# A change to a kernel

A Trainium2 kernel in raw Bass. Each change is traced through the code before it is run; then its result is given, and at the end why.

## The inputs

The reference program's inputs, by name, type and shape:

~~~text
L0_attn_x: float32 [4, 512, 256]
L0_attn_W_K: float32 [16, 128, 256]
L0_attn_W_Q: float32 [16, 128, 256]
L0_attn_W_V: float32 [16, 128, 256]
L0_attn_W_O: float32 [256, 2048]
L0_ffn_weight: float32 [256, 256]
L0_ffn_bias: float32 [256]
L1_attn_in_proj_w: float32 [256, 8512]
L1_attn_conv_w: float32 [4352, 4]
L1_attn_conv_b: float32 [4352]
L1_attn_dt_bias: float32 [64]
L1_attn_A_log: float32 [64]
L1_attn_D_param: float32 [64]
L1_attn_norm_w: float32 [4096]
L1_attn_out_proj_w: float32 [4096, 256]
L1_ffn_gate_w: float32 [704, 256]
L1_ffn_up_w: float32 [704, 256]
L1_ffn_down_w: float32 [256, 704]
L1_ffn_gate_s: float32 [704]
L1_ffn_up_s: float32 [704]
L1_ffn_down_s: float32 [256]
~~~

## The kernel

This version passes the check below. Parts that the changes do not touch are left out, as marked.

~~~python
from contextlib import ExitStack
import concourse.bass as bass
from concourse import mybir
F32 = mybir.dt.float32
BF16 = mybir.dt.bfloat16
F32R = mybir.dt.float32r
ALU = mybir.AluOpType
ACT = mybir.ActivationFunctionType
AX_X = mybir.AxisListType.X
P = 128
EPS = 1e-5
TAPS = 4
def two_layers(nc, x, wqkv, wo_t, w0, b0, w_pair, w_out, w_bc, w_dt, conv_par, dt_bias, a_log,
# ... lines 14 to 16 left out
    NT = S // P
    KT = D // P
    NPAIR = w_pair.shape[0]
# ... lines 20 to 25 left out
    W = NT * P
# ... lines 27 to 30 left out
    with ExitStack() as ctx:
        def sb(name, shape, dt=F32):
            return ctx.enter_context(nc.sbuf_tensor(name, shape, dt))
        def sem(name):
            return ctx.enter_context(nc.semaphore(name))
        bank = [ctx.enter_context(nc.psum_tensor(f"bank{i}", [P, 512], F32)) for i in range(8)]
        ident = sb("ident", [P, P])
        ident_bf = sb("ident_bf", [P, P], BF16)
        causal_bf = sb("causal_bf", [P, P], BF16)
        upto = sb("upto", [P, P])
        after = sb("after", [P, P])
# ... lines 42 to 83 left out
        mix = shared[:, 0:n_mix].rearrange("p (a h w) -> p a h w", a=2, h=2)
# ... lines 85 to 92 left out
        xs = place[:, 0:2 * W].rearrange("p (a w) -> p a w", a=2)
# ... lines 94 to 109 left out
        cb = sb("cb", [P, NT, P])
# ... lines 111 to 151 left out
        s_exp_done = sem("exp_done")
# ... lines 153 to 173 left out
        s_tap1 = sem("tap1")
        s_tap2 = sem("tap2")
        s_taps_done = sem("taps_done")
        s_conv_tanh = sem("conv_tanh")
        s_conv_silu = sem("conv_silu")
        s_b_turned = sem("b_turned")
        s_b_ev = sem("b_ev")
        s_cb_done = sem("cb_done")
        s_cb_ev = sem("cb_ev")
        s_dec_done = sem("dec_done")
        s_dec_ready = sem("dec_ready")
        s_xc_done = sem("xc_done")
        s_gate_tanh = sem("gate_tanh")
        s_gate_ready = sem("gate_ready")
        s_mix_exp0 = sem("mix_exp0")
        s_mix_exp1 = sem("mix_exp1")
        s_mix_ready = sem("mix_ready")
        s_carried = sem("carried")
        s_x_turned = sem("x_turned")
        s_xdt_ready = sem("xdt_ready")
        s_xw_ready = sem("xw_ready")
        s_state_done = sem("state_done")
        s_state_ev = sem("state_ev")
        s_grow_ev = sem("grow_ev")
        s_off_done = sem("off_done")
        s_off_scaled = sem("off_scaled")
        s_base_done = sem("base_done")
        s_diag_done = sem("diag_done")
# ... lines 202 to 212 left out
        s_ffn_silu = sem("ffn_silu")
        s_ffn_hid = sem("ffn_hid")
        s_ffn_out = sem("ffn_out")
        s_res_ready = sem("res_ready")
        s_y_done = sem("y_done")
# ... lines 218 to 223 left out
        s_out_ready = sem("out_ready")
        s_q_hi = sem("q_hi")
        s_k_hi = sem("k_hi")
        s_v_hi = sem("v_hi")
        s_pt_a_hi = sem("pt_a_hi")
        s_pt_b_hi = sem("pt_b_hi")
        s_pt_c_hi = sem("pt_c_hi")
        s_cum_done = sem("cum_done")
        s_cum_ev = sem("cum_ev")
        s_cum_hi = sem("cum_hi")
        s_cum_split = sem("cum_split")
        s_cum_turned = sem("cum_turned")
# ... lines 236 to 243 stand in the diff
        s_w_in1 = sem("w_in1")
        s_out_in0 = sem("out_in0")
# ... lines 246 to 255 stand in the diff
            return bank[bk][:].rearrange("p (t a e) -> p a t e", t=NT // 2, a=2)
        block = ctx.enter_context(nc.Block())
        FFN_BANKS = ((3, 4), (5, 7))
        N_EARLY, N_LATE = 8, 9
        NCONST = 8
        @block.sync
        def _(sp):
            early = [
                (w0_sb[:], w0), (conv_sb[:], conv_par), (exp_a[:], a_log.unsqueeze(0).to_broadcast([P, MH])),
                (gs_sb[:], gate_s), (us_sb[:], up_s), (ds_bc[:], down_s.unsqueeze(0).to_broadcast([P, D])),
                (dw_sb[:, 0:FT - 1, :], down_t[0:(FT - 1) * P, :].rearrange("(f p) d -> p f d", p=P)),
                (dw_sb[0:FR, FT - 1, :], down_t[(FT - 1) * P:F, :]),
            ]
            late = [
                (b0_bc[:], b0.unsqueeze(0).to_broadcast([P, D])), (wo_sb[:], wo_t), (wbc_sb[:], w_bc), (wdt_sb[:], w_dt),
                (dtb_bc[:], dt_bias.unsqueeze(0).to_broadcast([P, MH])), (d_sb[:], d_col), (norm_sb[:], norm_col),
# ... lines 272 to 283 left out
            def out_load(b, n, par):
                sp.wait_ge(s_out_ready, b * NPAIR + n + 1)
                sp.dma_start(raw_out[:, par, :], w_out[bass.ds(n, 1), :, :].rearrange("h p d -> p (h d)")).then_inc(out_in[par], 16)
            def sequence(b, last):
# ... lines 288 to 302 left out
                sp.wait_ge(s_y_done, b + 2)
# ... lines 304 to 316 left out
        def _(pool):
            for free, n in POOL_CREDITS:
                pool.sem_inc(free, n)
            pool.memset(ident[:], 0.0).then_inc(s_consts, 1)
            pool.memset(upto[:], 1.0).then_inc(s_consts, 1)
            pool.memset(after[:], 1.0).then_inc(s_consts, 1)
            pool.memset(ones[:], 1.0).then_inc(s_consts, 1)
            pool.memset(causal_bf[:], 0.0).then_inc(s_consts, 1)
            pool.memset(minus_half[:], -0.5).then_inc(s_consts, 1)
            pool.memset(ident_bf[:], 0.0).then_inc(s_consts, 1)
            pool.wait_ge(s_consts, 7)
            for t in (ident, ident_bf):
                pool.affine_select(out=t[:], in_=t[:], compare_op=ALU.not_equal, fill=1.0, base=0,
                                   pattern=[[-1, P]], channel_multiplier=1)
            pool.affine_select(out=upto[:], in_=upto[:], compare_op=ALU.is_ge, fill=0.0, base=0,
                               pattern=[[1, P]], channel_multiplier=-1)
            pool.affine_select(out=after[:], in_=after[:], compare_op=ALU.is_ge, fill=0.0, base=-1,
                               pattern=[[-1, P]], channel_multiplier=1)
            pool.affine_select(out=causal_bf[:], in_=causal_bf[:], compare_op=ALU.is_ge, fill=-1e10, base=0,
                               pattern=[[-1, P]], channel_multiplier=1).then_inc(s_consts, 1)
            def rstd_of(g, t0, t1):
                pool.wait_ge(s_ln_var, g + 1)
                pool.tensor_tensor(rstd[:, t0:t1], var_eps[:, t0:t1], minus_half[:, t0:t1], ALU.pow).then_inc(s_ln_rstd, 1)
            def split_low(slot, par, width):
                pool.wait_ge(s_w_hi, slot + 1)
                pool.tensor_tensor(w_r_flat[par][1][:, 0:width], raw[:, par, 0:width],
# ... lines 343 to 349 stand in the diff
                                   dec[:, 0:NT - 1, bass.ds(n * 2, 2)].unsqueeze(3).to_broadcast([P, NT - 1, 2, HD]),
                                   ALU.mult).then_inc(s_xw_ready, 1)
            def carry_states(b, n):
                N = b * NPAIR + n
                pool.wait_ge(s_state_ev, N + 2)
                for c in range(1, NT - 1):
                    if c > 1:
                        pool.wait_ge(s_carried, N * 4 + c * 2 - 2)
                    pool.tensor_tensor(carry[:].rearrange("p (h q) -> p h q", h=2),
                                       state[:, c - 1, :].rearrange("p (h q) -> p h q", h=2),
                                       dec[:, NT - 2 + c, bass.ds(n * 2, 2)].unsqueeze(2).to_broadcast([P, 2, HD]),
                                       ALU.mult).then_inc(s_carried, 1)
                    pool.wait_ge(s_carried, N * 4 + c * 2 - 1)
                    pool.tensor_tensor(state[:, c, :], state[:, c, :], carry[:], ALU.add).then_inc(s_carried, 1)
            def pick_heads(b, n, par):
                pool.tensor_tensor(pick[:, par, :], ident[:, bass.ds(n * 2, 2)], ident[:, bass.ds(n * 2 + MH, 2)],
# ... lines 366 to 369 left out
            def add_squares(b, n):
                N = b * NPAIR + n
                pool.wait_ge(s_squared, N + 2)
                pool.wait_ge(s_summed, N + b + 1)
                pool.tensor_tensor(sumsq[:], sumsq[:], square, ALU.add).then_inc(s_summed, 1)
            def normalised(b, first=False):
                rstd_of(b * 3, 0, NT)
                if not first:
                    x_bias(b)
            def x_bias(b):
                pool.wait_ge(s_late, 16 * N_LATE)
                pool.wait_ge(s_ln_xn, b * 3 + 1)
                pool.tensor_tensor(x_sb[:], x_sb[:], b0_bc[:].unsqueeze(1).to_broadcast([P, NT, D]), ALU.add).then_inc(s_x_bias, 1)
# ... lines 383 to 386 left out
            def sequence(b, last):
                with pool.Fori(1, NH // 2) as i:
                    for par in range(2):
                        split_low(b * SLOTS + i * 2 + par, par, 3 * D)
                pool.wait_ge(s_ss_done, b + 1)
                rstd_of(b * 3 + 1, 0, NT - 1)
                pool.memset(sumsq[:], 0.0).then_inc(s_summed, 1)
                rstd_of(b * 3 + 2, NT - 1, NT)
                pick_heads(b, 0, 0)
                pick_heads(b, 1, 1)
                xn_low(b * 2 + 1)
                split_low(b * SLOTS + NH, 0, 2 * D)
# ... lines 399 to 405 stand in the diff
                        split_low(b * SLOTS + NH + n + 2, par, 2 * D)
                    elif not last:
# ... lines 408 to 425 stand in the diff
                pool.tensor_tensor(rms[:], ms_eps[:], minus_half[:], ALU.pow).then_inc(s_rms_ready, 1)
            normalised(0, first=True)
            xn_low(0)
            for h in range(2):
                split_low(h, h, 3 * D)
            x_bias(0)
            with pool.Fori(0, NB - 1) as b:
                sequence(b, False)
            sequence(NB - 1, True)
        @block.tensor
        def _(pe):
            for free, n in PE_CREDITS:
                pe.sem_inc(free, n)
            mm = pe.matmul
            def mm3(out, w, m, start, stop, **kw):
                for i, (a, b) in enumerate(((0, 1), (1, 0), (0, 0))):
                    ins = mm(out, lhsT=w(a), rhs=m(b), start=(start and i == 0), stop=(stop and i == 2), **kw)
                return ins
            pe.wait_ge(s_consts, NCONST)
            def turn_norm(g, tiles, banks):
                pe.wait_ge(s_ln_xn, g + 1)
                for d in range(KT):
                    for t in tiles:
                        ins = pe.transpose(bank[banks[d]][:, t * P:(t + 1) * P], xn[:, t, d * P:(d + 1) * P], ident[:])
# ... lines 450 to 472 left out
            def score(b, h, par):
# ... lines 474 to 476 left out
                pe.wait_ge(s_exp_done, N + 1)
                for q, bk, at in ((3, 2, 0), (2, 3, 0), (0, 3, 384), (1, 4, 0)):
                    w = (q + 1) * P
                    mm3(bank[bk][:, at:at + w], lambda i: q_r[:, i, q * P:(q + 1) * P], lambda i: k_r[:, i, 0:w], True, True)
                    mm(bank[bk][:, at + w - P:at + w], lhsT=ident_bf[:], rhs=causal_bf[:], start=False, stop=True,
                       skip_group_check=True).then_inc(s_scores_done, 1)
            def turn_probs(b, h, par):
                N = b * NH + h
                pe.wait_ge(s_norm_done, N + 1)
                pe.wait_ge(s_y_done, b + 1)
# ... lines 487 to 489 left out
                for q in range(NT):
                    ins = pe.transpose(bank[5][:, q * P:(q + 1) * P], prob[:, par, P_AT[q]:P_AT[q] + P], ident[:])
                ins.then_inc(s_turned_a, 1)
                pe.wait_ge(s_pt_b, N + 1)
                for k, q in ((1, 1), (1, 2), (1, 3), (3, 3)):
                    at = PT_AT[k] - PT_AT[1] + (q - k) * P
                    ins = pe.transpose(bank[6][:, at:at + P], prob[:, par, P_AT[q] + k * P:P_AT[q] + (k + 1) * P], ident[:])
                ins.then_inc(s_turned_b, 1)
                pe.wait_ge(s_z_ev, N + 1)
                for q in (2, 3):
                    ins = pe.transpose(bank[7][:, (q - 2) * P:(q - 1) * P], prob[:, par, P_AT[q] + 2 * P:P_AT[q] + 3 * P], ident[:])
                ins.then_inc(s_turned_c, 1)
            def weigh_values(b, h, par):
# ... lines 503 to 507 left out
                for k in range(NT):
                    ins = mm3(bank[7][:, k * P:W], lambda i: v_r[:, par, i, k, :], lambda i: prob_r[:, i, PT_AT[k]:PT_AT[k] + W - k * P],
                              k == 0, True, skip_group_check=True)
# ... lines 511 to 513 left out
            def out_heads(t, heads):
                for h in heads:
                    mm(bank[t][:, 0:D], lhsT=z_t[:, h, t * P:(t + 1) * P], rhs=wo_sb[:, h, :], start=(h == 0), stop=False)
            def attention_out(b):
                for t, first in ((2, 0), (0, NH - 2), (1, NH - 2), (3, 0)):
                    out_heads(t, range(first, NH - 2))
                    pe.wait_ge(s_z_ev, (b + 1) * NH + 1)
                    out_heads(t, range(NH - 2, NH))
                    for k in range(KT):
                        ins = mm(bank[t][:, 0:D], lhsT=xn_t[:, k, t * P:(t + 1) * P], rhs=w0_t[:, k, :],
                                 start=False, stop=(k == KT - 1))
                    ins.then_inc(s_attn_out, 1)
            def ffn_hidden(b, f):
                m = P if f < FT - 1 else FR
                pe.wait_ge(s_ffn_hid, b * FT + f + 1)
                for w, bk, done in ((gw_sb, FFN_BANKS[f % 2][0], s_ffn_gate), (uw_sb, FFN_BANKS[f % 2][1], s_ffn_up)):
                    for k in range(KT):
                        ins = mm(bank[bk][0:m, :], lhsT=w[:, k, f * P:f * P + m], rhs=xn_t[:, k, :], start=(k == 0), stop=(k == KT - 1))
                    ins.then_inc(done, 1)
            def ffn_down(b):
                pe.wait_ge(s_ffn_hid, (b + 1) * FT + 2)
                for t in range(NT):
                    for f in range(FT):
                        m = P if f < FT - 1 else FR
                        ins = mm(out_tile(FFN_BANKS[1], t), lhsT=f_hid[0:m, f, t * P:(t + 1) * P], rhs=dw_sb[0:m, f, :],
                                 start=(f == 0), stop=(f == FT - 1))
                ins.then_inc(s_ffn_out, 1)
            def mamba_start(b):
                for t in range(NT):
                    for k in range(KT):
                        ins = mm(bank[2][:, t * MH:(t + 1) * MH], lhsT=xn_t[:, k, t * P:(t + 1) * P], rhs=wdt_sb[:, k, :],
                                 start=(k == 0), stop=(k == KT - 1))
                ins.then_inc(s_dt_done, 1)
                for i in range(2):
                    for k in range(KT):
                        ins = mm(bank[i][:], lhsT=wbc_sb[:, k, i * P:(i + 1) * P], rhs=xn_t[:, k, :], start=(k == 0), stop=(k == KT - 1))
# ... lines 550 to 552 left out
                for i, (part, c) in enumerate([(after, c) for c in range(NT - 1)] + [(ones, c) for c in range(1, NT - 1)]):
                    ins = mm(bank[2][:, i * MH:(i + 1) * MH], lhsT=part[:], rhs=da[:, c, 0, :], start=True, stop=True)
                ins.then_inc(s_dec_done, 1)
                for t in range(NT):
                    ins = mm(bank[6][:, t * P:(t + 1) * P], lhsT=da[:, t, :, :].rearrange("p a h -> p (a h)"), rhs=upto[:],
# ... lines 558 to 560 left out
                pe.wait_ge(s_conv_silu, b * (NPAIR + 2) + 3)
                for t in range(NT):
                    ins = pe.transpose(bank[0][:, t * P:(t + 1) * P], b_t[:, t * P:(t + 1) * P], ident[:])
                ins.then_inc(s_b_turned, 1)
                for t in range(NT):
                    ins = mm(bank[1][:, t * P:(t + 1) * P], lhsT=b_t[:, t * P:(t + 1) * P], rhs=c_t[:, t * P:(t + 1) * P],
# ... lines 567 to 570 left out
                for t in range(NT):
                    ins = pe.transpose(bank[6][:, t * P:(t + 1) * P], cum[:, t * P:(t + 1) * P], ident[:])
                ins.then_inc(s_cum_turned, 1)
                ffn_hidden(b, 2)
                pe.wait_ge(s_xn_lo, (b * 2 + 2) * KT)
                pe.wait_ge(s_cb_ev, b + 1)
                project_x(b, 0, 0)
                ffn_hidden(b, 3)
                ffn_hidden(b, 4)
                ffn_hidden(b, 5)
                pe.wait_ge(s_b_ev, b + 1)
                project_gate(b, 0, 0)
                pe.wait_ge(s_dec_ready, b + 1)
                pe.wait_ge(s_cum_neg_ready, b + 1)
# ... lines 585 to 591 stand in the diff
                pe.wait_ge(s_taps_done, N + b * 2 + 2)
# ... lines 593 to 619 stand in the diff
                pe.wait_ge(s_xw_ready, N + 1)
                pe.wait_ge(s_off_scaled, N + 1)
                for c in range(NT - 1):
                    ins = mm(bank[2][:, c * P:(c + 1) * P], lhsT=b_sb[:, c, :], rhs=x_w[:, c, :], start=True, stop=True)
                ins.then_inc(s_state_done, 1)
            def off_block(b, n, par):
                N = b * NPAIR + n
                pe.wait_ge(s_carried, (N + 1) * 4)
                for c in range(1, NT):
                    ins = mm(bank[2][:, (c - 1) * P:c * P], lhsT=state[:, c - 1, :], rhs=c_t[:, c * P:(c + 1) * P], start=True, stop=True)
# ... lines 630 to 637 stand in the diff
                        ins = mm(bank[5][h * HD:(h + 1) * HD, c * P:(c + 1) * P], lhsT=x_dt[:, par, c, h * HD:(h + 1) * HD],
                                 rhs=mix[:, par, h, c * P:(c + 1) * P], start=True, stop=True)
                ins.then_inc(s_diag_done, 1)
            def project_out(b, n, par, first, last):
                N = b * NPAIR + n
                pe.wait_ge(s_hid_split, N + 2)
                pe.wait_ge(s_out_ready, N + 3)
                for t in range(NT):
                    ins = mm3(out_tile((6, 7), t), lambda i: hid_r[:, par, i, t * P:(t + 1) * P], lambda i: wo_r[:, par, i, :],
                              first and t % 2 == 0, last, skip_group_check=True)
                ins.then_inc(s_projected, 1)
            def first_qk(b):
                project_qk(b, 0, 0, lows=b * 2 * KT)
            def sequence(b, last):
                def head(h, par, more):
                    if more:
# ... lines 654 to 657 left out
                    if more:
                        score(b, h + 1, 1 - par)
                    weigh_values(b, h, par)
                    if more and par == 1:
# ... lines 662 to 672 left out
                out_heads(1, range(NH - 2))
                weigh_values(b, NH - 1, 1)
                attention_out(b)
                turn_norm(b * 3 + 1, range(NT - 1), (0, 1))
                turn_norm(b * 3 + 2, (NT - 1,), (0, 1)).then_inc(s_ln_turned, 1)
                pe.wait_ge(s_ln_xnt, b * 2 + 2)
                pe.wait_ge(s_xnt_half, b * 2 + 2)
                mamba_start(b)
                pe.wait_ge(s_res_ready, b + 1)
                if not last:
                    turn_norm(b * 3 + 3, range(NT), (6, 7)).then_inc(s_ln_turned, 1)
# ... lines 684 to 704 stand in the diff
                pair(1, 1, True, before=1)
                if not last:
                    pe.wait_ge(s_ln_xnt, b * 2 + 3)
                    pe.wait_ge(s_xnt_half, b * 2 + 3)
                pair(2, 0, True)
                pair(3, 1, True)
                with pe.Fori(2, NPAIR // 2 - 1) as i:
                    for par in range(2):
                        pair(i * 2 + par, par, True)
                pair(NPAIR - 2, 0, True)
                pair(NPAIR - 1, 1, False)
# ... lines 716 to 726 left out
                for t in range(NT):
                    ins = mm(bank[5][:, t:t + 1], lhsT=sumsq[:, t * P:(t + 1) * P], rhs=ones[:, 0:1], start=True, stop=True)
# ... lines 729 to 735 left out
            for o in range(KT):
                for k in range(KT):
                    ins = pe.transpose(bank[5][:, k * D + o * P:k * D + (o + 1) * P], w0_sb[:, o, k * P:(k + 1) * P], ident[:])
# ... lines 739 to 744 left out
        def _(act):
            for free, n in ACT_CREDITS:
                act.sem_inc(free, n)
            A = act.activation
            def copy_out(dst, src, done):
                A(dst, src, ACT.Copy).then_inc(done, 1)
            def high_out(dst, src, ready, count, done):
                act.wait_ge(ready, count)
                A(dst, src, ACT.Copy).then_inc(done, 1)
# ... lines 754 to 759 left out
            def w_high(slot, par, width):
                act.wait_ge(w_in[par], (slot - par + 2) * 8)
                A(w_r_flat[par][0][:, 0:width], raw[:, par, 0:width], ACT.Copy).then_inc(s_w_hi, 1)
            def exps(b, h, par):
                N = b * NH + h
                act.wait_ge(s_bias_done, N + 1)
                for q, bk, at in ((3, 2, 0), (2, 3, 0), (0, 3, 384), (1, 4, 0)):
                    w = (q + 1) * P
                    ins = A(prob[:, par, P_AT[q]:P_AT[q] + w], bank[bk][:, at:at + w], ACT.Exp,
                            bias=bias[:, par, q:q + 1], scale=SCALE, accum_out=total[:, par, q:q + 1])
                ins.then_inc(s_exp_done, 1)
# ... lines 771 to 776 left out
            def xn_high(k):
                act.wait_ge(s_ln_xnt, k + 1)
                act.wait_ge(s_xnt_half, k + 1)
                A(xn_r[:, 0, :, :], xn_t[:], ACT.Copy).then_inc(s_xn_hi, 1)
            def out_high(b, n, par):
                N = b * NPAIR + n
                act.wait_ge(out_in[par], (N - par + 2) * 8)
                act.wait_ge(s_projected, N + 1)
                A(wo_r[:, par, 0, :], raw_out[:, par, :], ACT.Copy, scale=norm_sb[:, bass.ds(n, 1)]).then_inc(s_out_hi, 1)
            def hid_high(b, n, par):
                N = b * NPAIR + n
                act.wait_ge(s_hid_ready, N + 2)
                act.wait_ge(s_projected, N + 1)
                A(hid_r[:, par, 0, :], hid, ACT.Copy).then_inc(s_hid_hi, 1)
            def squares(b, n):
# ... lines 792 to 794 left out
                A(square, hid, ACT.Square).then_inc(s_squared, 1)
            def gate_tanh(b, n, par):
                N = b * NPAIR + n
                act.wait_ge(s_w_used, b * NPAIR + n + 1)
                act.wait_ge(s_gate_ready, N + 1)
                A(gate_th[:], bank[0][:], ACT.Tanh, scale=0.5).then_inc(s_gate_tanh, 1)
            def tap_now(k, ch, src):
                act.wait_ge(s_conv_silu, k + 1)
                A(conv_acc[:], src, ACT.Identity, bias=conv_sb[:, ch, TAPS:TAPS + 1],
                  scale=conv_sb[:, ch, TAPS - 1:TAPS]).then_inc(s_tap0, 1)
            def conv_tanh(k):
                act.wait_ge(s_taps_done, k + 1)
                A(conv_th[:], conv_acc[:], ACT.Tanh).then_inc(s_conv_tanh, 1)
# ... lines 808 to 810 left out
            def ffn_tanh(b, f):
                m = P if f < FT - 1 else FR
                act.wait_ge(s_ffn_gate, b * FT + f + 1)
                act.wait_ge(s_ffn_silu, b * FT + f + 1)
                A(f_th[0:m, f % 2, :], bank[FFN_BANKS[f % 2][0]][0:m, :], ACT.Tanh, scale=gs_sb[0:m, f:f + 1]).then_inc(s_ffn_tanh, 1)
# ... lines 816 to 818 left out
            def sequence(b, last):
                def head(h, par, more, ahead):
                    if ahead and par == 1:
                        act.wait_ge(s_v_done, b * NH + h + 1)
                        w_high(b * SLOTS + h + 2, par, 3 * D)
                    if more:
# ... lines 825 to 828 left out
                    if ahead and par == 0:
                        act.wait_ge(s_v_done, b * NH + h + 2)
                        w_high(b * SLOTS + h + 2, par, 3 * D)
                    if more:
# ... lines 833 to 842 left out
                K = b * (NPAIR + 2)
                act.wait_ge(s_dt_absed, b + 1)
                A(dt_sb[:], dt_tmp[:], ACT.Exp, scale=-1.0).then_inc(s_dt_exp, 1)
                act.wait_ge(s_bc_done, b * 2 + 1)
                tap_now(K, NPAIR, bank[0][:])
                act.wait_ge(s_dt_exp, b + 1)
                A(dt_tmp[:], dt_sb[:], ACT.Ln, bias=1.0).then_inc(s_dt_ln, 1)
                conv_tanh(K)
                ffn_tanh(b, 0)
                act.wait_ge(s_bc_done, b * 2 + 2)
                tap_now(K + 1, NPAIR + 1, bank[1][:])
                xn_high(b * 2 + 1)
                conv_tanh(K + 1)
                act.wait_ge(s_dec_done, b + 1)
                A(dec[:].rearrange("p c h -> p (c h)"), bank[2][:, 0:(2 * NT - 3) * MH], ACT.Exp).then_inc(s_dec_ready, 1)
# ... lines 858 to 866 left out
                pair_conv_start(b, 0)
                conv_tanh(K + 2)
                ffn_tanh(b, 3)
                ffn_tanh(b, 4)
                ffn_tanh(b, 5)
                gate_tanh(b, 0, 0)
                def decays(n, par):
                    N = b * NPAIR + n
                    act.wait_ge(s_cum_spread, N + 1)
                    for h in range(2):
# ... lines 877 to 885 stand in the diff
                mixes(0, 0, 0)
                mixes(0, 0, 1)
                if not last:
                    xn_half(b * 2 + 2, 6)
                def pair(n, par, more, ahead, first=False):
                    N = b * NPAIR + n
                    if more:
                        pair_conv_start(b, n + 1)
                    if ahead:
                        act.wait_ge(s_w_used, N + 1)
                        w_high(b * SLOTS + NH + n + 2, par, 2 * D)
                    elif not last:
                        act.wait_ge(s_w_used, N + 1)
                        w_high((b + 1) * SLOTS + par, par, 3 * D)
# ... lines 900 to 925 stand in the diff
                    for par in range(2):
                        pair(i * 2 + par, par, True, True)
                pair(NPAIR - 2, 0, True, False)
                pair(NPAIR - 1, 1, False, False)
                if not last:
                    v_high(b + 1, 0, 0, 0)
                hid_high(b, NPAIR - 1, 1)
                squares(b, NPAIR - 1)
                if not last:
                    exps(b + 1, 0, 0)
# ... lines 936 to 943 left out
            A(exp_a[:], exp_a[:], ACT.Exp).then_inc(s_setup_act, 1)
# ... lines 945 to 949 left out
        def _(dve):
            for free, n in DVE_CREDITS:
                dve.sem_inc(free, n)
            stt = dve.scalar_tensor_tensor
            tt = dve.tensor_tensor
            ts = dve.tensor_scalar
            def low_of(dst, src, high, ready, count, done):
                dve.wait_ge(ready, count)
                tt(dst, src, high.bitcast(F32), ALU.subtract).then_inc(done, 1)
# ... lines 959 to 970 left out
            def ln_apply(g, src, tiles):
                dve.wait_ge(s_ln_rstd, g + 1)
                for t in tiles:
                    ins = ts(xn[:, t, :], src[:, t, :], meanvar[:, t, 0:1], rstd[:, t:t + 1], ALU.subtract, ALU.mult)
# ... lines 975 to 985 left out
            def probs_low(b, h):
                N = b * NH + h
                for lo, up, bk, ready, done in ((0, 512, 5, s_pt_a_hi, s_pt_a), (512, 1024, 6, s_pt_b_hi, s_pt_b), (1024, NP, 7, s_pt_c_hi, s_pt_c)):
                    low_of(prob_r[:, 1, lo:up], bank[bk][:, 0:up - lo], prob_r[:, 0, lo:up], ready, N + 1, done)
            def maxima(b, h, par):
# ... lines 991 to 997 left out
                ts(bias[:, par, :], neg_max[:, par, :], SCALE, None, ALU.mult).then_inc(s_bias_done, 1)
            def normalise(b, h, par):
                N = b * NH + h
                dve.wait_ge(s_exp_done, N + 2)
                dve.reciprocal(inv_total[:, par, :], total[:, par, :]).then_inc(s_inv_done, 1)
                dve.wait_ge(s_inv_done, N + 1)
                for q in range(NT):
                    pr = prob[:, par, P_AT[q]:P_AT[q] + (q + 1) * P]
                    ins = ts(pr, pr, inv_total[:, par, q:q + 1], None, ALU.mult)
                ins.then_inc(s_norm_done, 1)
            def pair_gate(b, n, par):
                N = b * NPAIR + n
                dve.wait_ge(s_gate_tanh, N + 1)
                stt(out=gate[:, par, :], in0=gate_th[:], scalar=1.0, in1=bank[0][:], op0=ALU.add, op1=ALU.mult).then_inc(s_gate_ready, 1)
            def conv_tap(k, ch, src, back):
                dve.wait_ge((s_tap0, s_tap1, s_tap2)[back - 1], k + 1)
                stt(out=conv_acc[:, back:W], in0=src[:, 0:W - back], scalar=conv_sb[:, ch, TAPS - 1 - back:TAPS - back],
                    in1=conv_acc[:, back:W], op0=ALU.mult, op1=ALU.add).then_inc((s_tap1, s_tap2, s_taps_done)[back - 1], 1)
            def conv_taps(k, ch, src):
                for back in range(1, TAPS):
                    conv_tap(k, ch, src, back)
            def conv_end(k, dst):
                dve.wait_ge(s_conv_tanh, k + 1)
                stt(out=dst, in0=conv_th[:], scalar=1.0, in1=conv_acc[:], op0=ALU.add, op1=ALU.mult).then_inc(s_conv_silu, 1)
            def ffn_hid(b, f):
# ... lines 1023 to 1026 left out
                dve.wait_ge(s_ffn_hid, N + 1)
                stt(out=f_silu[0:m, f % 2, :], in0=f_th[0:m, f % 2, :], scalar=1.0, in1=bank[o][0:m, :], op0=ALU.add, op1=ALU.mult).then_inc(s_ffn_silu, 1)
                dve.wait_ge(s_ffn_silu, N + 3)
                dve.wait_ge(s_ffn_up, N + 1)
                stt(out=f_hid[0:m, f, :], in0=bank[u][0:m, :], scalar=us_sb[0:m, f:f + 1], in1=f_silu[0:m, f % 2, :], op0=ALU.mult, op1=ALU.mult).then_inc(s_ffn_hid, 1)
# ... lines 1032 to 1037 left out
            def sequence(b, last):
                def head(h, par, more):
                    N = b * NH + h
                    if more:
# ... lines 1042 to 1045 left out
                    if more:
# ... lines 1047 to 1050 left out
                    if more:
# ... lines 1052 to 1062 left out
                for i, t in enumerate((2, 0, 1, 3)):
                    dve.wait_ge(s_attn_out, b * NT + i + 1)
                    tt(x2[:, t, :], bank[t][:, 0:D], x_sb[:, t, :], ALU.add).then_inc(s_x2_done, 1)
# ... lines 1066 to 1073 left out
                K = b * (NPAIR + 2)
                dve.wait_ge(s_dt_done, b + 1)
                tt(dt_raw[:], bank[2][:, 0:NT * MH].rearrange("p (t h) -> p t h", t=NT),
                   dtb_bc[:].unsqueeze(1).to_broadcast([P, NT, MH]), ALU.add).then_inc(s_dt_biased, 1)
                dve.wait_ge(s_dt_biased, b + 1)
                stt(out=wide(dt_tmp), in0=wide(dt_raw), scalar=-1.0, in1=wide(dt_raw), op0=ALU.mult, op1=ALU.max).then_inc(s_dt_absed, 1)
                conv_taps(K, NPAIR, bank[0])
                dve.wait_ge(s_dt_ln, b + 1)
                stt(out=wide(dt_sb), in0=wide(dt_raw), scalar=0.0, in1=wide(dt_tmp), op0=ALU.max, op1=ALU.add).then_inc(s_dt_ready, 1)
                dve.wait_ge(s_dt_ready, b + 1)
                for i in range(2):
                    ins = stt(out=da[:, :, i, :], in0=dt_sb[:], scalar=-1.0, in1=exp_a[:].unsqueeze(1).to_broadcast([P, NT, MH]),
                              op0=ALU.mult, op1=ALU.mult)
                ins.then_inc(s_da_ready, 1)
                conv_end(K, b_t[:])
                ffn_hid(b, 0)
                conv_taps(K + 1, NPAIR + 1, bank[1])
                conv_end(K + 1, c_t[:])
                dve.wait_ge(s_cum_hi, b + 1)
                dve.tensor_copy(cum, bank[6][:]).then_inc(s_cum_ev, 1)
# ... lines 1094 to 1100 stand in the diff
                conv_taps(K + 2, 0, bank[1])
                conv_end(K + 2, xs[:, 0, :])
                for f in range(3, FT):
                    ffn_hid(b, f)
                pair_gate(b, 0, 0)
                if not last:
                    first_layernorm(b + 1)
                dve.wait_ge(s_ffn_out, b + 1)
                for i in range(2):
                    part = x2[:, 2 * i:2 * i + 2, :].rearrange("p t d -> p (t d)")
                    ins = tt(part, bank[FFN_BANKS[1][i]][:], part, ALU.add)
# ... lines 1112 to 1114 left out
                def out_low(n, par):
                    dve.wait_ge(s_out_hi, b * NPAIR + n + 1)
                    stt(out=wo_r[:, par, 1, :], in0=raw_out[:, par, :], scalar=norm_sb[:, bass.ds(n, 1)],
                        in1=wo_r[:, par, 0, :].bitcast(F32), op0=ALU.mult, op1=ALU.subtract).then_inc(s_out_ready, 1)
                def tail(n, par):
                    N = b * NPAIR + n
                    def base():
                        dve.wait_ge(s_diag_done, N + 1)
                        stt(out=y, in0=xs[:, par, :], scalar=d_sb[:, n:n + 1] if isinstance(n, int) else d_sb[:, bass.ds(n, 1)],
                            in1=bank[5][:], op0=ALU.mult, op1=ALU.add).then_inc(s_base_done, 1)
                    def off():
                        dve.wait_ge(s_off_done, N + 2)
                        dve.wait_ge(s_grow_ev, N + 1)
                        tt(y_in[:], bank[2][:, 0:W - P], grow[:, par, 0:W - P], ALU.mult).then_inc(s_off_scaled, 1)
                    def total_y():
                        dve.wait_ge(s_off_scaled, N + 2)
                        dve.wait_ge(s_base_done, N + 2)
                        tt(y[:, P:W], y[:, P:W], y_in[:], ALU.add).then_inc(s_y_ready, 1)
                    def gated():
                        dve.wait_ge(s_y_ready, N + 1)
                        dve.wait_ge(s_squared, N + 1)
                        dve.wait_ge(s_hid_split, N + 1)
# ... lines 1137 to 1143 stand in the diff
                    if not first:
# ... lines 1145 to 1180 stand in the diff
                    for par in range(2):
                        pair(i * 2 + par, par, True)
                pair(NPAIR - 2, 0, True)
                pair(NPAIR - 1, 1, False)
                out_low(NPAIR - 1, 1)
                if not last:
                    v_low(b + 1, 0, 0, 0)
                for step in tail(NPAIR - 1, 1):
                    step()
                if not last:
                    maxima(b + 1, 0, 0)
                dve.wait_ge(s_ss_done, b + 2)
                ts(ms_eps[:], bank[5][:, 0:NT], 1.0 / (NPAIR * P), 4 * EPS, ALU.mult, ALU.add).then_inc(s_ms_ready, 1)
# ... lines 1194 to 1198 left out
                for t in range(NT):
                    ins = stt(out=x2[:, t, :], in0=bank[6 + t // 2][:, (t % 2) * D:(t % 2 + 1) * D], scalar=rms[:, t:t + 1],
                              in1=x2[:, t, :], op0=ALU.mult, op1=ALU.add)
                ins.then_inc(s_y_done, 1)
# ... lines 1203 to 1211 left out
            ts(w0_sign[:], w0_sb[:], 0.0, 2.0, ALU.is_ge, ALU.mult).then_inc(s_setup_dve, 1)
            dve.wait_ge(s_setup_dve, 2)
            ts(w0_sign[:], w0_sign[:], -1.0, 1.0 / D, ALU.add, ALU.mult).then_inc(s_setup_sign, 1)
            dve.wait_ge(s_setup_sign, 1)
            for o in range(KT):
                ins = stt(out=w0_t[:, o, :], in0=w0_sign[:, o, :], scalar=w0_abs[:, o:o + 1], in1=w0_sb[:, o, :], op0=ALU.mult, op1=ALU.subtract)
            ins.then_inc(s_setup_sign, 1)
            dve.wait_ge(s_setup_sign, 2)
            tt(w0_sb[:], w0_t[:], w0_sb[:], ALU.add).then_inc(s_setup_dve, 1)
            dve.wait_ge(s_setup_pe, 1)
            dve.tensor_copy(w0_t[:].rearrange("p k d -> p (k d)"), bank[5][:]).then_inc(s_setup_dve, 1)
            ts(conv_sb[:], conv_sb[:], 0.5, None, ALU.mult)
            ts(gs_sb[:], gs_sb[:], 0.5, None, ALU.mult).then_inc(s_setup_dve, 1)
            dve.wait_ge(s_setup_dve, 5)
            tt(us_sb[:], us_sb[:], gs_sb[:], ALU.mult)
            tt(dw_sb[:, 0:FT - 1, :], dw_sb[:, 0:FT - 1, :], ds_bc[:].unsqueeze(1).to_broadcast([P, FT - 1, D]), ALU.mult)
            tt(dw_sb[0:FR, FT - 1, :], dw_sb[0:FR, FT - 1, :], ds_bc[0:FR, :], ALU.mult).then_inc(s_setup_dve, 1)
# ... lines 1229 to 1286 left out
~~~

## The check

Each version is built for the chip and then run in the instruction-level simulator with its race detector on. The run must end, and the outputs must be finite and agree with the reference within bounds. A version can fail by a data race, a semaphore race, a deadlock, NaN or inf, wrong values, a read of memory that it has not written, or a refusal by the build. The simulator fills memory that was never written with NaN and refuses most reads of bytes that still belong to an earlier tile.

## Change 1, to the kernel above

~~~diff
--- before.py
+++ after.py
@@ -236,8 +236,6 @@
         s_cum_neg_ready = sem("cum_neg_ready")
         s_pick_ready = sem("pick_ready")
         s_cum_spread = sem("cum_spread")
-        s_cum0_done = sem("cum0_done")
-        s_cum1_done = sem("cum1_done")
         s_hid_hi = sem("hid_hi")
         s_hid_split = sem("hid_split")
         s_w_in0 = sem("w_in0")
@@ -246,10 +244,11 @@
         s_out_in1 = sem("out_in1")
         w_in, out_in = (s_w_in0, s_w_in1), (s_out_in0, s_out_in1)
         PE_CREDITS = ((s_z_done, 1), (s_state_done, 1), (s_off_done, 1), (s_projected, 2), (s_ss_done, 1))
-        ACT_CREDITS = ((s_exp_done, 1), (s_state_ev, 1), (s_mix_exp1, 1))
+        ACT_CREDITS = ((s_exp_done, 1), (s_state_ev, 1))
         DVE_CREDITS = ((s_k_ev, 1), (s_v_ev, 1), (s_pt_a, 1), (s_pt_b, 1), (s_z_ev, 1), (s_x2_done, 1), (s_gate_ready, 1),
                        (s_conv_silu, 1), (s_off_scaled, 1), (s_base_done, 1), (s_hid_ready, 1),
-                       (s_ffn_silu, 2), (s_ffn_hid, 2), (s_y_done, 1), (s_out_ready, 2))
+                       (s_ffn_silu, 2), (s_ffn_hid, 2), (s_y_done, 1), (s_out_ready, 2), (s_mix_ready, 1),
+                       (s_xdt_ready, 1))
         POOL_CREDITS = ((s_hid_split, 1), (s_squared, 1), (s_w_ready, 2), (s_stored, 16))
         SLOTS = NH + NPAIR
         def v_half(bk):
@@ -343,7 +342,7 @@
                                    w_r_flat[par][0][:, 0:width].bitcast(F32), ALU.subtract).then_inc(s_w_ready, 1)
             def weigh_x(b, n, par):
                 N = b * NPAIR + n
-                pool.wait_ge(s_xdt_ready, N + 1)
+                pool.wait_ge(s_xdt_ready, N + 2)
                 pool.wait_ge(s_state_done, N + 1)
                 pool.tensor_tensor(x_w.rearrange("p c (h q) -> p c h q", h=2),
                                    x_dt[:, par, 0:NT - 1, :].rearrange("p c (h q) -> p c h q", h=2),
@@ -399,7 +398,7 @@
                 split_low(b * SLOTS + NH + 1, 1, 2 * D)
                 if not last:
                     normalised(b + 1)
-                def pair(n, par, ahead, first=False):
+                def pair(n, par, ahead, before=2):
                     weigh_x(b, n, par)
                     if ahead:
                         pick_heads(b, n + 2, par)
@@ -408,18 +407,20 @@
                         split_low((b + 1) * SLOTS + par, par, 3 * D)
                         if par == 0:
                             xn_low(b * 2 + 2)
+                    if before > 1:
+                        add_squares(b, n - 2)
                     carry_states(b, n)
-                    if not first:
+                    if before > 0:
                         hid_low(b, n - 1, 1 - par)
-                        add_squares(b, n - 1)
                 pool.wait_ge(s_dec_ready, b + 1)
-                pair(0, 0, True, first=True)
-                pair(1, 1, True)
+                pair(0, 0, True, before=0)
+                pair(1, 1, True, before=1)
                 with pool.Fori(1, NPAIR // 2 - 1) as i:
                     for par in range(2):
                         pair(i * 2 + par, par, True)
                 pair(NPAIR - 2, 0, False)
                 pair(NPAIR - 1, 1, False)
+                add_squares(b, NPAIR - 2)
                 hid_low(b, NPAIR - 1, 1)
                 add_squares(b, NPAIR - 1)
                 pool.wait_ge(s_ms_ready, b + 1)
@@ -585,7 +586,6 @@
                 pe.wait_ge(s_ffn_hid, b * FT + 7)
                 spread_cum(b, 0, 0)
                 ffn_down(b)
-                mask_cum(b, 0)
             def project_x(b, n, par):
                 N = b * NPAIR + n
                 pe.wait_ge(s_w_ready, b * SLOTS + NH + n + 3)
@@ -593,27 +593,22 @@
                 project(bank[1][:], par, 1).then_inc(s_xc_done, 1)
             def project_gate(b, n, par):
                 pe.wait_ge(s_gate_ready, b * NPAIR + n + 1)
+                pe.wait_ge(s_xdt_ready, b * NPAIR + n + 1)
                 project(bank[0][:], par, 0).then_inc(s_w_used, 1)
             def spread_cum(b, n, par):
                 N = b * NPAIR + n
                 pe.wait_ge(s_pick_ready, N + 1)
-                pe.wait_ge(s_mix_exp1, N + 1)
+                pe.wait_ge(s_mix_ready, N + 1)
                 for h in range(2):
                     ins = mm(bank[3 + h][:], lhsT=pick[:, par, h:h + 1].to_broadcast([P, P]), rhs=cum_r[:],
                              start=True, stop=True)
                 ins.then_inc(s_cum_spread, 1)
-            def mask_cum(b, n):
-                pe.wait_ge(s_grow_ev, b * NPAIR + n + 1)
-                for h, done in ((0, s_cum0_done), (1, s_cum1_done)):
-                    mm(bank[3 + h][:].rearrange("p (t i) -> p t i", t=NT), lhsT=causal_bf[:],
-                       rhs=ident_bf[:].unsqueeze(1).to_broadcast([P, NT, P]), start=False, stop=True,
-                       skip_group_check=True).then_inc(done, 1)
             def turn_x(b, n, par):
                 N = b * NPAIR + n
                 pe.wait_ge(s_conv_silu, N + b * 2 + 4)
-                pe.wait_ge(s_mix_exp0, N + 1)
+                pe.wait_ge(s_gate_ready, N + 2)
                 for t in range(NT):
-                    ins = pe.transpose(bank[3][:, t * P:(t + 1) * P], xs[:, par, t * P:(t + 1) * P], ident[:])
+                    ins = pe.transpose(bank[0][:, t * P:(t + 1) * P], xs[:, par, t * P:(t + 1) * P], ident[:])
                 ins.then_inc(s_x_turned, 1)
             def make_states(b, n, par):
                 N = b * NPAIR + n
@@ -630,8 +625,8 @@
                 ins.then_inc(s_off_done, 1)
             def in_block(b, n, par):
                 N = b * NPAIR + n
-                pe.wait_ge(s_mix_ready, N + 1)
-                pe.wait_ge(s_xdt_ready, N + 1)
+                pe.wait_ge(s_mix_ready, N + 2)
+                pe.wait_ge(s_xdt_ready, N + 2)
                 pe.wait_ge(s_base_done, N + 1)
                 for c in range(NT):
                     for h in range(2):
@@ -684,21 +679,18 @@
                 def pair(n, par, more, before=2):
                     turn_x(b, n, par)
                     if not more and not last:
-                        pe.wait_ge(s_gate_ready, (b + 1) * NPAIR + 1)
+                        pe.wait_ge(s_xdt_ready, (b + 1) * NPAIR + 1)
                         pe.wait_ge(s_taps_done, (b + 1) * (NPAIR + 2))
                         first_qk(b + 1)
                     if more:
                         project_x(b, n + 1, 1 - par)
+                        project_gate(b, n + 1, 1 - par)
                     if before > 0:
                         off_block(b, n - 1, 1 - par)
                     if more:
-                        pe.wait_ge(s_xdt_ready, b * NPAIR + n + 1)
                         spread_cum(b, n + 1, 1 - par)
                     if before > 1:
                         project_out(b, n - 2, par, isinstance(n, int) and n == 2, False)
-                    if more:
-                        mask_cum(b, n + 1)
-                        project_gate(b, n + 1, 1 - par)
                     make_states(b, n, par)
                     in_block(b, n, par)
                 pair(0, 0, True, before=0)
@@ -877,9 +869,9 @@
                         ins = A(grow[h * HD:(h + 1) * HD, par, 0:W - P], bank[3 + h][h * HD:(h + 1) * HD, P:W], ACT.Exp)
                     ins.then_inc(s_grow_ev, 1)
                 def mixes(n, par, h):
-                    act.wait_ge((s_cum0_done, s_cum1_done)[h], b * NPAIR + n + 1)
+                    act.wait_ge(s_grow_ev, b * NPAIR + n + 1)
                     for c in range(NT):
-                        ins = A(mix[:, par, h, c * P:(c + 1) * P], bank[3 + h][:, c * P:(c + 1) * P], ACT.Exp,
+                        ins = A(bank[3 + h][:, c * P:(c + 1) * P], bank[3 + h][:, c * P:(c + 1) * P], ACT.Exp,
                                 bias=cum_neg[:, c, bass.ds(n * 2 + h, 1)])
                     ins.then_inc((s_mix_exp0, s_mix_exp1)[h], 1)
                 decays(0, 0)
@@ -900,26 +892,23 @@
                         if par == 1:
                             qk_high(b + 1, 0)
                     if more:
+                        gate_tanh(b, n + 1, 1 - par)
                         act.wait_ge(s_off_scaled, N + 1)
                         decays(n + 1, 1 - par)
                         if not ahead and not last:
                             act.wait_ge(s_w_used, N + 2)
                             xn_high(b * 2 + 2)
+                        conv_tanh(K + n + 3)
                         mixes(n + 1, 1 - par, 0)
-                    if not first:
-                        hid_high(b, n - 1, 1 - par)
-                    if more:
-                        conv_tanh(K + n + 3)
                     act.wait_ge(s_state_done, N + 2)
                     act.wait_ge(s_off_done, N + 1)
                     copy_out(state[:].rearrange("p c q -> p (c q)"), bank[2][:, 0:W - P], s_state_ev)
                     if more:
-                        gate_tanh(b, n + 1, 1 - par)
-                    out_high(b, n, par)
-                    if more:
                         mixes(n + 1, 1 - par, 1)
                     if not first:
+                        hid_high(b, n - 1, 1 - par)
                         squares(b, n - 1)
+                    out_high(b, n, par)
                 pair(0, 0, True, True, first=True)
                 pair(1, 1, True, True)
                 with act.Fori(1, NPAIR // 2 - 1) as i:
@@ -1094,7 +1083,8 @@
                 low_of(cum_r[MH:P, :], bank[6][MH:P, :], cum_r[MH:P, :], s_cum_hi, b + 1, s_cum_split)
                 ffn_hid(b, 1)
                 dve.wait_ge(s_cb_done, b + 1)
-                dve.tensor_copy(cb[:].rearrange("p t i -> p (t i)"), bank[1][:]).then_inc(s_cb_ev, 1)
+                tt(cb[:], bank[1][:].rearrange("p (t i) -> p t i", t=NT), upto[:].unsqueeze(1).to_broadcast([P, NT, P]),
+                   ALU.mult).then_inc(s_cb_ev, 1)
                 dve.wait_ge(s_cum_turned, b + 1)
                 ts(cum_neg[:], bank[6][:].rearrange("p (t h) -> p t h", t=NT)[:, :, 0:MH], -1.0, None, ALU.mult).then_inc(s_cum_neg_ready, 1)
                 ffn_hid(b, 2)
@@ -1137,7 +1127,8 @@
                         tt(hid, y, gate[:, par, :], ALU.mult).then_inc(s_hid_ready, 1)
                     return base, off, total_y, gated
                 def mixed(par, h):
-                    return tt(mix[:, par, h, :], mix[:, par, h, :], cb[:].rearrange("p t i -> p (t i)"), ALU.mult)
+                    return stt(out=mix[:, par, h, :], in0=bank[3 + h][:], scalar=1.0, in1=cb[:].rearrange("p t i -> p (t i)"),
+                               op0=ALU.min, op1=ALU.mult)
                 def pair(n, par, more, first=False):
                     N = b * NPAIR + n
                     ch = n + 1 if isinstance(n, int) else bass.ds(n + 1, 1)
@@ -1145,36 +1136,33 @@
                         base, off, total_y, gated = tail(n - 1, 1 - par)
                         dve.wait_ge(s_hid_ready, N)
                         base()
-                    dve.wait_ge(s_conv_silu, K + n + 4)
                     dve.wait_ge(s_x_turned, N + 1)
                     tt(x_dt[:, par, :, :].rearrange("p t (h q) -> p t h q", h=2),
-                       bank[3][:].rearrange("p (t h q) -> p t h q", t=NT, h=2),
+                       bank[0][:].rearrange("p (t h q) -> p t h q", t=NT, h=2),
                        dt_sb[:, :, bass.ds(n * 2, 2)].unsqueeze(3).to_broadcast([P, NT, 2, HD]), ALU.mult).then_inc(s_xdt_ready, 1)
                     dve.wait_ge(s_mix_exp0, N + 1)
                     mixed(par, 0)
-                    dve.wait_ge(s_mix_exp1, N + 2)
+                    dve.wait_ge(s_mix_exp1, N + 1)
                     mixed(par, 1).then_inc(s_mix_ready, 1)
+                    if more:
+                        conv_tap(K + n + 3, ch, bank[1], 1)
+                        conv_tap(K + n + 3, ch, bank[1], 2)
                     if not first:
                         off()
-                    if more:
-                        conv_tap(K + n + 3, ch, bank[1], 1)
-                    if not first:
-                        total_y()
-                    if more:
-                        conv_tap(K + n + 3, ch, bank[1], 2)
-                    if not first:
-                        gated()
                     if more:
                         conv_tap(K + n + 3, ch, bank[1], 3)
                     elif not last:
                         qk_low(b + 1, 0)
                     if not first:
-                        out_low(n - 1, 1 - par)
+                        total_y()
+                        gated()
                     if more:
                         conv_end(K + n + 3, xs[:, 1 - par, :])
                         if not first:
                             dve.wait_ge(s_hid_ready, N + 1)
                         pair_gate(b, n + 1, 1 - par)
+                    if not first:
+                        out_low(n - 1, 1 - par)
                 pair(0, 0, True, first=True)
                 pair(1, 1, True)
                 with dve.Fori(1, NPAIR // 2 - 1) as i:
~~~

### Trace

1. Diff in order.
- Semaphores `s_cum0_done`, `s_cum1_done` go. The `s_mix_exp1` credit goes; `s_mix_ready` and `s_xdt_ready` each gain a credit of 1.
- Pool: `weigh_x` waits N+2; `add_squares` lags two pairs and moves before `carry_states`; the epilogue gains one call.
- PE: `mask_cum` goes, `project_gate` waits `s_xdt_ready`, `spread_cum` waits `s_mix_ready`, `turn_x` moves from bank 3 to bank 0, `in_block` counts rise, `project_gate` moves early.
- ACT: `mixes` works in place in banks 3 and 4; `gate_tanh`, `conv_tanh`, `hid_high`, `out_high` move.
- DVE: `cb` is multiplied by `upto`; `mixed` takes min(bank, 1) times `cb`; x_dt reads bank 0; taps, `off`, `gated`, `out_low` are reordered.

2. Does the new mask have the right orientation? `cb` comes from lhsT=`b_t`, rhs=`c_t`, so partition j is the source and free i the time. `upto` keeps 1.0 where i - p >= 0, so i >= j survives, diagonal included. The removed mask had lhsT=`causal_bf`, which keeps row >= column and fills -1e10 elsewhere; times the identity this gives out[j,i] = causal[i,j], kept for i >= j. The masks agree.

3. Does the clamp change kept values? `cum` sums `da`, which is negative, within a tile. For i >= j the exponent is at most 0 up to rounding, so min with 1.0 alters only rounding. For i < j the exponent is positive and exp may be huge or inf. `min` turns inf into 1.0, and 1.0 times 0.0 is 0. No inf times 0 occurs, so nothing non-finite reaches `mix`. An inf can still sit in bank 3 or 4; the printed check speaks of outputs, and the input ranges are not printed. This remains a risk.

4. Operands. `mixed` has in0 in PSUM and in1 in SBUF, and the `cb` product likewise: one PSUM tensor each, within the Trainium skill's PSUM page limit of one PSUM tensor input per VectorE instruction. ACT reads and writes fp32 PSUM, which is legal. `upto` was built by Pool; DVE reads it after `s_cb_done`, issued by PE after `pe.wait_ge(s_consts, NCONST)`. Closed.

5. Counts. After x_dt of pair N, `s_xdt_ready` is 1+N+1 = N+2. `weigh_x` N+2 and `in_block` N+2 mean the current pair. `project_gate(n+1)` waits (N+1)+1 = N+2, x_dt(n). For N=0 `project_gate` waits 1, met by the credit. `s_mix_ready`: `in_block` N+2 is the current pair; `spread_cum(n+1)` waits N+2, both heads of n read. `s_mix_exp1` without credit is N+1 after head 1 of N, and DVE waits N+1. All agree.

6. Bank 0. `turn_x(n)` waits `s_gate_ready` N+2 = credit plus N+1 gates, so `pair_gate(n)` has read bank 0, and its `s_gate_tanh` wait puts the tanh read earlier. Next `project_gate(n+1)` waits for x_dt(n). At pair 0 `project_gate(b,0,0)` comes after `s_b_ev`. For the last pair, `s_xdt_ready >= (b+1)*NPAIR+1` covers x_dt of NPAIR-1 before `first_qk`; gate reads are covered by `turn_x`. Ordered.

7. Banks 3 and 4. `spread_cum(n+1)` is after `s_mix_ready(n)`. `decays` reads, then `mixes` waits `s_grow_ev` N+1 before overwriting. DVE reads bank 3+h only after its `s_mix_exp`. At N=0 of a sequence `s_ffn_hid >= b*FT+7` is credit 2 plus five, so f=4, the last user of banks 3 and 4 before it, has been read. Afterwards `in_block` of the last pair waits `s_mix_ready`, so later scores on PE follow the last DVE read. No collision.

8. Is the mix buffer free when DVE writes `mix[:, par]`? Its previous reader is `in_block(n-2)`. `base()` of n-1 waited `s_diag_done >= N`, which includes n-2 and n-1. Pairs 0 and 1: `in_block` of the previous sequence was awaited by its final tail. `x_dt[par]` has the same cover.

9. The removed wait `s_conv_silu, K+n+4` on DVE: who orders `xs[:, par]` before `base()` of n? DVE waits `s_x_turned` N+1, and PE raised it after `s_conv_silu` N+2b+4, which is 1+K+n+3, the same count. Closed transitively.

10. Cycle test, middle pair n=4, b=0.
- PE: `turn_x(4)`; project_x(5) needs taps of 4; gate(5) needs x_dt(4), which on DVE needs only `in_block(3)` and `x_turned`.
- DVE: mixed(4) needs ACT exp1 of 4 from ACT pair 3; taps 1 and 2 need tap0 from `pair_conv_start`; `off` of 3 needs `off_block(3)`, which needs `s_carried >= 16`, from Pool pair 3.
- ACT: `gate_tanh(5)` needs `s_w_used` 6; `s_off_scaled >= 5` is credit plus four, `off` of 3; decays(5) needs spread(5), which needs mixed(4), already before `off`; `conv_tanh` needs tap 3, placed before `total_y` and `gated`.
- PE: project_out(2) needs hid_split >= 4 (`hid_low(2)`, Pool pair 3) and out_ready >= 5 (`out_low(2)`, end of DVE pair 3). Then make_states(4), then the ACT state copy, exp1 of 5, `hid_high(3)`.
- `gated` of 3 needs squared >= 4 (squares(2), ACT pair 3) and split >= 4. Every edge points backward.

11. First and last trips. Pair 0 has `before=0` on Pool and PE, and `first=True` on ACT and DVE. At n=1 PE runs `off_block(0)` without `project_out`. At NPAIR-2 Pool's `xn_low` waits for ACT's `xn_high`, which comes after `decays` and `s_w_used` N+2; neither needs Pool's later carry. In the last pair `qk_high` needs `first_qk`, issued after x_dt; DVE's `qk_low` follows `off`, and `off_block` follows `first_qk` on PE. No loop appears.

12. Lagging `add_squares`. Pool pair n adds n-2 after `s_squared >= N`, credit 1 plus squares through n-2. The epilogue adds NPAIR-2 and NPAIR-1, so each is added once. `s_summed >= N+b+1` still counts. Overwriting `square` by squares(n-1) must wait for add(n-2); formerly this also followed from program order before `weigh_x(n)`. The waits of `squares` (lines 792 to 794) and the layout of `square` and `x_w` are left out, so an alias overwritten by the earlier `weigh_x` cannot be checked. Printed lines show no fault.

13. Moved gate and output work. `pair_gate(n+1)` overwrites `gate[1-par]` after `gated` of n-1 and `s_hid_ready` N+1. `gate_th` is rewritten after `s_gate_ready` N'+1. `decays(n+1)` overwrites `grow[1-par]` after `off` of n-1. `out_high(n)` needs projected N+1, credit 2 plus projections through n-2, which PE issues before `make_states(n)`. `out_low(n-1)` needs `out_high(n-1)`, at the end of ACT pair n-1. Closed.

14. Weighing. No certain fault was found. The riskiest new access is the in-place exp in banks 3 and 4 read by DVE, closed by `s_grow_ev`, `s_mix_exp0`/`s_mix_exp1` and `s_mix_ready`. Residual risks are an inf in the unmasked exp, absorbed by `ALU.min`, and the unseen placement of `square`. The forecast is a pass.

Verdict before the run: it passes the check (chance of passing: 70 in 100).

### Result

The version produced NaN or inf.

~~~text
NonfiniteError: dt.float32@bank3_set:[[512, 128], [1, 128]]_acted has 2067 nonfinite elements, 12.615966796875%
~~~

## Trying a fix

Step 3 named this risk: the 2067 nonfinite elements in `bank3_set`, 12.6 percent of its shown 128 by 128 view, are unmasked exponentials in `mixes`. The exponent must be capped before `ACT.Exp`; Relu on the negated exponent does this on ScalarE without restoring `mask_cum`.

~~~diff
--- before.py
+++ after.py
@@ -189,4 +189,5 @@
         s_mix_exp1 = sem("mix_exp1")
         s_mix_ready = sem("mix_ready")
+        s_mix_capped = sem("mix_capped")
         s_carried = sem("carried")
         s_x_turned = sem("x_turned")
@@ -872,7 +873,9 @@
                     act.wait_ge(s_grow_ev, b * NPAIR + n + 1)
                     for c in range(NT):
-                        ins = A(bank[3 + h][:, c * P:(c + 1) * P], bank[3 + h][:, c * P:(c + 1) * P], ACT.Exp,
-                                bias=cum_neg[:, c, bass.ds(n * 2 + h, 1)])
-                    ins.then_inc((s_mix_exp0, s_mix_exp1)[h], 1)
+                        ins = A(bank[3 + h][:, c * P:(c + 1) * P], bank[3 + h][:, c * P:(c + 1) * P], ACT.Relu,
+                                bias=cum_neg[:, c, bass.ds(n * 2 + h, 1)], scale=-1.0)
+                    ins.then_inc(s_mix_capped, 1)
+                    act.wait_ge(s_mix_capped, (b * NPAIR + n) * 2 + h + 1)
+                    A(bank[3 + h][:], bank[3 + h][:], ACT.Exp, scale=-1.0).then_inc((s_mix_exp0, s_mix_exp1)[h], 1)
                 decays(0, 0)
                 mixes(0, 0, 0)
@@ -1087,5 +1090,5 @@
                    ALU.mult).then_inc(s_cb_ev, 1)
                 dve.wait_ge(s_cum_turned, b + 1)
-                ts(cum_neg[:], bank[6][:].rearrange("p (t h) -> p t h", t=NT)[:, :, 0:MH], -1.0, None, ALU.mult).then_inc(s_cum_neg_ready, 1)
+                ts(cum_neg[:], bank[6][:].rearrange("p (t h) -> p t h", t=NT)[:, :, 0:MH], 1.0, None, ALU.mult).then_inc(s_cum_neg_ready, 1)
                 ffn_hid(b, 2)
                 conv_taps(K + 2, 0, bank[1])
~~~

Relu of cum[j] - cum[i] is at least 0, so the following Exp with scale -1.0 stays between 0 and 1, and kept elements keep their value. `s_mix_capped` rises twice per pair, heads 0 and 1 in order, so the count 2N+h+1 fits. The risks are a left-out reader of `cum_neg`, whose sign is now positive, and the unseen placement of `square` under the lagged additions. A pass is likely. Chance of passing: 80 in 100.

The patched version passed the check.

The pass confirms that capping the exponent with `ACT.Relu` before `ACT.Exp` cures the overflow and keeps `mask_cum` out; the patched version was not run on a chip. The patch adds a second ScalarE pass with a wait to each `mixes`. `ALU.min` with 1.0 is now redundant up to the rounding of `ACT.Exp`, while `upto` is still needed, since discarded entries become 1. The name `cum_neg` now misleads, as it holds the sum without the negation. The sum itself is of the negative `da`, so its values are not positive, as the try had it. Whether a left-out line also reads `cum_neg` cannot be seen; only the pass speaks for that. The discarded entries of `mix` come out as 0 with or without the patch; what the patch removes is the inf in the banks.

## Why change 1 failed

The deciding rule comes from the message: a ScalarE activation's result (`_acted`) with nonfinite elements fails, here an intermediate one in PSUM, before DVE reads it. Before the change, `mask_cum` added -1e10 to the discarded entries ahead of the Exp, which then gave 0.

On a chip (not run) the code's arithmetic gives min(inf, 1.0) = 1.0, times 0.0 from `upto`, so `mix` is 0. The next `spread_cum` overwrites the bank with `start=True`. The objection is likely the checker's only.

The trace in hindsight. Step 3 went wrong. It saw the overflow ("exp may be huge or inf", "An inf can still sit in bank 3 or 4"), then discounted it because "the printed check speaks of outputs". The check's list of failures says "NaN or inf" without confining it to outputs.

The very operand `scalar=1.0` with `ALU.min` showed that values above 1 were expected. Up to 127 steps of `da` can add up between two positions of one tile, so passing 88.7, about where fp32 Exp overflows, was plausible, though the input ranges are not printed. Step 14 repeated the error by calling the inf "absorbed by `ALU.min`". The counts in steps 5 and 7 hold on recount, and the patched version passed with them unchanged.

To carry over. When a mask moves from before an exponential to after it, bound the exponent of the entries to be discarded unless their range is known to stay below the overflow, and treat an overflow in the intermediate as a failure under this check even if a later min and a zero factor remove it.
